# A change to a kernel

A Trainium2 kernel in raw Bass. Each change is traced through the code before it is run; then its result is given, and at the end why.

## The inputs

From the reference program:

~~~python
kernel_name = 'mk_flamingo_gated_d2_seqx_r8_0c19dd'
~~~

The reference program's inputs, by name, type and shape:

~~~text
x: float32 [16, 64, 256]
ctx_1024: float32 [16, 64, 128]
mask_BxS2_bf1: bool [16, 64]
g_xattn: float32 [2]
g_ffn: float32 [2]
L0_xattn_Wq: float32 [256, 2048]
L0_xattn_Wk: float32 [128, 2048]
L0_xattn_Wv: float32 [128, 2048]
L0_xattn_Wo: float32 [2048, 256]
L0_xattn_gq: float32 [128]
L0_xattn_gk: float32 [128]
L0_ffn_weight: float32 [256, 256]
L0_ffn_scale: float32 [256]
L1_xattn_Wq: float32 [256, 2048]
L1_xattn_Wk: float32 [128, 1024]
L1_xattn_Wv: float32 [128, 1024]
L1_xattn_Wo: float32 [2048, 256]
L1_ffn_Wq: float32 [256, 256]
L1_ffn_Wk: float32 [256, 256]
L1_ffn_Wv: float32 [256, 256]
L1_ffn_Wo: float32 [256, 256]
L1_ffn_w_ln1: float32 [256]
L1_ffn_w_ln2: float32 [256]
L1_ffn_Wr: float32 [8, 256]
L1_ffn_Wg: float32 [8, 512, 256]
L1_ffn_Wu: float32 [8, 512, 256]
L1_ffn_Wd: float32 [8, 256, 512]
~~~

## The kernel

This version passes the check below. Parts that the changes do not touch are left out, as marked.

~~~python
from contextlib import ExitStack
import concourse.bass as bass
from concourse import mybir
F32 = mybir.dt.float32
F32R = mybir.dt.float32r
BF16 = mybir.dt.bfloat16
I32 = mybir.dt.int32
U32 = mybir.dt.uint32
U8 = mybir.dt.uint8
ALU = mybir.AluOpType
ACT = mybir.ActivationFunctionType
AX = mybir.AxisListType
P = 128
NB, SQ, DM = 16, 64, 256
CD, HD = 128, 128
NH, NKV = 16, 8
NT = NB * SQ // P
KC = DM // P
HALF = NB * SQ // 2
PAIRS = NH // 2
UNITS = 2 * PAIRS
NE, INTER = 8, 512
IC = INTER // P
AH, AD = 16, 16
BANK = 512
BIG = 1e30
EPS = 1e-5
SMALL = 9 * 16
def build(nc, a):
    with ExitStack() as ctx:
        def sb(name, shape, dt=F32):
            return ctx.enter_context(nc.sbuf_tensor(name, shape, dt))
        def sem(name):
            return ctx.enter_context(nc.semaphore(name))
        x_res = sb("x_res", [P, NT, DM])
        ctxT = sb("ctxT", [P, NB * SQ])
        ctx_tok = sb("ctx_tok", [P, NT, CD])
        reg_a = sb("reg_a", [P, 4096])
# ... lines 39 to 44 left out
        kT = sb("kT", [P, 2048])
        probs = sb("probs", [P, NB, SQ])
        probsT = sb("probsT", [P, 4, 2, P])
        ident = sb("ident", [P, P])
        swap = sb("swap", [P, P])
        causal = sb("causal", [P, SQ], BF16)
        ident_b = sb("ident_b", [P, P], BF16)
        head_mask = sb("head_mask", [P, 8])
        mask_add = sb("mask_add", [P, NB, SQ], BF16)
        mask_any = sb("mask_any", [P, NB])
        gates = sb("gates", [P, 4])
# ... lines 56 to 74 left out
        row_max, row_sum, row_rec = (sb(n, [P, 2, AH]) for n in ("row_max", "row_sum", "row_rec"))
# ... lines 76 to 84 left out
        tiny = sb("tiny", [P, 12, NT])
        xT_h = sb("xT_h", [P, KC, NB * SQ], F32R)
        xT_l = sb("xT_l", [P, KC, NB * SQ], F32R)
        w_r = sb("w_r", [P, 6144], F32R)
        wr_r = sb("wr_r", [P, 2, KC, NE], F32R)
# ... lines 90 to 118 left out
        qT2 = qT[:, :].rearrange("p (k n) -> p k n", k=KC)
        kT2 = kT[:, :].rearrange("p (k n) -> p k n", k=KC)
        kexp = reg_e[:, :].rearrange("p (s b k n) -> p s b k n", s=2, b=2, k=KC)
        vexp = reg_d[:, :].rearrange("p (b n) -> p b n", b=NB)
        vexp_v = reg_d[:, :].rearrange("p (b g r d) -> p b g r d", b=NB, g=8, r=2)
# ... lines 124 to 137 left out
        psum = [ctx.enter_context(nc.psum_tensor(f"bank{i}", [P, BANK], F32)) for i in range(8)]
        Y = psum[0:4]
        R = psum[4:8]
        def y_tile(t):
            return Y[t // 2][:, DM * (t % 2):DM * (t % 2 + 1)]
        def f(ap):
            return ap.bitcast(F32)
# ... lines 145 to 148 left out
        S = {n: sem(n) for n in (
# ... lines 150 to 154 left out
            "aw_high", "aw_low", "qk2_mm", "q2", "k2", "v2_mm", "v2", "vs_mm", "vs_a", "vs_v",
            "kexp_v", "kexp_p", "s2_mm", "s2_row_max", "s2_sub", "s2_exp", "s2_rec", "x1", "pt2_mm", "pt2",
            "av2_mm", "h2", "hT_mm", "hT_high", "hT_low", "wo2_mm", "x2",
            "wr_high", "wr_low", "route_mm", "top_gap", "top_exp",
            "gu_high", "gu_low", "dn_high", "dn_low", "gu_mm", "silu", "prod", "act_high", "act_low", "y_mm", "y_added",
            "cw_now", "out_ready", "dve_step", "pool_step")}
        LAYER = ("wk_low", "proj", "squares", "sumsq", "sumsq_eps", "rnorm", "scaled", "qk_mm", "qk",
# ... lines 162 to 166 left out
            def __init__(self, eng, s):
                self.eng, self.s, self.n = eng, s, 0
            def __call__(self, ins):
                ins.then_inc(self.s, 1)
                self.n += 1
                self.eng.wait_ge(self.s, self.n)
        def v_parts(bank):
            return bank[:, :].rearrange("p (t g r d) -> p t g r d", t=2, g=8, r=2)
        def xT_half(part, k, hf):
            return part[:, k, HALF * hf:HALF * (hf + 1)]
        block = ctx.enter_context(nc.Block())
        @block.sync
        def _(sp):
            def load(name, dst, src):
                sp.dma_start(dst, src).then_inc(ld[name], 16)
# ... lines 182 to 190 left out
            load("wk0_rest", wk_raw[:, 512:2048], a["wk0"][:, 512:2048])
            for dst, src in ((gates[:, :], a["gates"].unsqueeze(0).broadcast_to([P, 4])),
                             (causal[:, :], a["c_causal"]),
                             (ident_b[:, :], a["c_ident_b"]), (head_mask[:, :], a["c_heads"]),
                             (iota8[:, :], a["c_iota"]), (swap[:, :], a["c_swap"]), (w_ln[:, :, :], a["w_ln"]),
                             (ffn_scale[:, :], a["ffn_scale"].unsqueeze(0).broadcast_to([P, DM])),
                             (mask_u8[:, :], a["mask"].unsqueeze(0).broadcast_to([P, NB * SQ]))):
                load("small", dst, src)
            load("wr", wr_raw[:, :, :], a["wr"])
# ... lines 200 to 222 left out
            def __init__(self, i, c):
                self.i, self.c = i, c
            def at(self, off):
                return Unit(self.i, self.c + off)
            def there(self):
                return not isinstance(self.i, int) or 0 <= 2 * self.i + self.c < UNITS
            def count(self, per, k):
                return self.i * (2 * per) + (self.c * per + k)
            def after_zero(self, per, k):
                return not isinstance(self.i, int) or self.count(per, k) > 0
            def half(self):
                return self.c % 2
            def first(self):
                return isinstance(self.i, int) and 2 * self.i + self.c in (0, 1)
        def step_is(n, k):
            return isinstance(n.i, int) and 2 * n.i + n.c == k
        def pair_there(j):
            return not isinstance(j, int) or 0 <= j < PAIRS
        def aw_part(n):
            part = {2: 0, 3: 1}.get(2 * n.i + n.c) if isinstance(n.i, int) else None
            if part is None:
                return None
            w = slice(2 * part, 2 * part + 2)
            return part, aw[:, w, 0, :], aw[:, w, 1, :], attn_raw.rearrange("p (w n) -> p w n", w=4)[:, w, :]
        def vo_turn(n, j):
            g = 3 * (2 * n.i + n.c + 2) + j if isinstance(n.i, int) else -1
            return g if j < 3 and 0 <= g < PAIRS else None
        def pipeline(eng, step, lead):
            if lead == 3:
                step(Unit(-2, 1))
            for i in (-1, 0, 1):
                for c in (0, 1):
                    step(Unit(i, c))
            with eng.Fori(2, PAIRS - 2) as i:
                for c in (0, 1):
                    step(Unit(i, c))
            for i in (PAIRS - 2, PAIRS - 1, PAIRS):
                for c in (0, 1):
                    step(Unit(i, c))
        @block.tensor
        def _(pe):
            def split_mm(out, lh, ll, rh, rl, start, stop):
                pe.matmul(out, lh, rh, start=start, stop=False, skip_group_check=True)
                pe.matmul(out, lh, rl, start=False, stop=False, skip_group_check=True)
                return pe.matmul(out, ll, rh, start=False, stop=stop, skip_group_check=True)
            def x_transposes(norm, halves=(0, 1), banks=R):
                for hf in halves:
                    for k in range(KC):
                        for t in range(4):
                            pe.wait_ge(S["normed"], 8 * norm + 4 * hf + t + 1)
                            ins = pe.transpose(banks[2 * hf + k][:, P * t:P * (t + 1)],
                                               nb[:, 4 * hf + t, P * k:P * (k + 1)], ident[:, :])
                        ins.then_inc(S["xT_mm"], 1)
            pe.wait_ge(ld["ident"], 16)
            x_transposes(0)
            def probs_T(L, n, bank):
                pe.wait_ge(L["prob"], n.count(1, 1))
                for j in range(4):
                    b = 8 * n.half() + 2 * j
                    ins = pe.transpose(bank[:, P * j:P * (j + 1)],
                                       probs[:, b:b + 2, :].rearrange("p b k -> p (b k)"), ident[:, :])
                ins.then_inc(L["pt_mm"], 1)
            def attend(L, n, part, bank):
                pe.wait_ge(L["pt_a"], n.count(1, 1))
                pe.wait_ge(L["pt_v"], n.count(1, 1))
                for jj in range(2):
                    j = 2 * part + jj
                    ins = pe.matmul(bank[:, 256 * jj:256 * (jj + 1)], ctx_tok[:, 4 * n.half() + j, :],
                                    probsT[:, j, :, :].rearrange("p b (h q) -> p h b q", h=2), start=True, stop=True)
                ins.then_inc(L["av_mm"], 1)
            def project_out(L, n, tiles):
                pe.wait_ge(L["ac_low"], n.count(2, 2))
                pe.wait_ge(L["vo_low"], n.i + (n.c // 2 + 1))
                for j in tiles:
                    t = 4 * n.half() + j
                    for hh in range(2):
                        ins = split_mm(y_tile(t), ac_h[:, hh, t, :], ac_l[:, hh, t, :], vo_h[:, hh, :], vo_l[:, hh, :],
                                       start=n.first() and t % 2 == 0 and hh == 0, stop=False)
                if tiles[-1] == 3:
                    ins.then_inc(L["o_mm"], 1)
            def project_qk(u, j, bank):
                t = 4 * u.half() + j
                if j == 0:
                    pe.wait_ge(L0["w_low"], u.i + (u.c // 2 + 1))
                    pe.wait_ge(L0["wk_low"], u.i + (u.c // 2 + 1))
                for k in range(KC):
                    split_mm(bank[:, 0:256], xT_h[:, k, P * t:P * (t + 1)], xT_l[:, k, P * t:P * (t + 1)],
                             wq_h[:, k, :], wq_l[:, k, :], k == 0, k == KC - 1)
                split_mm(bank[:, 256:512], ctxT_h[:, P * t:P * (t + 1)], ctxT_l[:, P * t:P * (t + 1)],
                         wk_h, wk_l, True, True).then_inc(L0["proj"], 1)
            def qk_T(u, j, bank):
                pe.wait_ge(L0["scaled"], u.count(4, j + 1))
                for g in range(4):
                    ins = pe.transpose(bank[:, P * g:P * (g + 1)], raw[:, j, g, :], ident[:, :])
                ins.then_inc(L0["qk_mm"], 1)
# ... lines 318 to 330 left out
            def step0(n):
# ... lines 332 to 373 left out
                if u2.there():
                    if u3.there():
                        pe.wait_ge(L0["squares"], u3.count(4, 1))
                    else:
                        pe.wait_ge(L0["sub"], u1.count(1, 1))
                    qk_T(u2, 3, R[0])
# ... lines 380 to 403 left out
            def m1_product(g):
                for k in range(KC):
                    for hh in range(2):
                        o = P * (2 * k + hh)
                        w = DM * (2 * g + hh) + P * k
                        ins = pe.matmul(R[g % 4][:, o:o + P], wq_raw[:, w:w + P], wk1T[:, CD * g:CD * (g + 1)],
                                        start=True, stop=True)
                ins.then_inc(S["m1_mm"], 1)
# ... lines 412 to 429 left out
            for g in range(PAIRS):
                pe.wait_ge(*((S["m1"], g + 5) if g < 4 else (S["vo1"], g - 3)))
                for hh in range(2):
                    h = 2 * g + hh
# ... lines 434 to 438 left out
            def project_t(u, hh, bank):
                if hh == 0:
                    pe.wait_ge(L1["w_low"], u.i + (u.c // 2 + 1))
                for k in range(KC):
                    ins = split_mm(bank[:, :], wq_h[:, k, P * hh:P * (hh + 1)], wq_l[:, k, P * hh:P * (hh + 1)],
                                   xT_half(xT_h, k, u.half()), xT_half(xT_l, k, u.half()), k == 0, k == KC - 1)
                ins.then_inc(L1["proj"], 1)
            def step1(n):
                u1, u2, um = n.at(1), n.at(2), n.at(-1)
                B = [R[(2 * n.half() + k) % 4] for k in range(4)]
                if u1.there():
                    pe.wait_ge(L1["qk"], u1.count(2, 2))
                    for j in range(4):
                        for b in range(2):
                            t = 4 * u1.half() + j
                            ins = pe.matmul(B[0][:, 64 * (2 * j + b):64 * (2 * j + b + 1)],
                                            qT_v[:, t, b, :, :].rearrange("p h q -> p (h q)"),
                                            ctxT[:, SQ * (2 * t + b):SQ * (2 * t + b + 1)], start=True, stop=True)
                    ins.then_inc(L1["scores"], 1)
                if u2.there():
                    project_t(u2, 0, B[1])
                if n.there():
                    if um.there():
                        pe.wait_ge(L1["ac_low"], um.count(2, 1))
                    probs_T(L1, n, B[2])
                if um.there():
                    project_out(L1, um, (0, 1))
                if u2.there():
                    if step_is(n, -2):
                        x_transposes(2, (1,))
                        pe.wait_ge(S["xT_low"], 12)
                    project_t(u2, 1, B[3])
                if n.there():
                    if u1.there():
                        pe.wait_ge(L1["masked"], u1.count(1, 1))
                    attend(L1, n, 0, B[0])
                    if u2.there():
                        pe.wait_ge(L1["qk"], u2.count(2, 1))
                    attend(L1, n, 1, B[1])
                if um.there():
                    project_out(L1, um, (2, 3))
            pe.wait_ge(S["xT_low"], 10)
            pipeline(pe, step1, 2)
            x_transposes(3, (0,))
            pe.wait_ge(S["aw_low"], 2)
            for hf in range(2):
                pe.wait_ge(S["xT_low"], 12 + 2 * hf + 2)
                for w in range(2):
                    if hf == 0 and w == 1:
                        x_transposes(3, (1,))
                    for oc in range(KC):
                        bank = (Y, R)[hf][2 * w + oc]
                        for k in range(KC):
                            ins = split_mm(bank[:, :], aw_h[:, w, k, P * oc:P * (oc + 1)],
                                           aw_l[:, w, k, P * oc:P * (oc + 1)],
                                           xT_half(xT_h, k, hf), xT_half(xT_l, k, hf), k == 0, k == KC - 1)
                        ins.then_inc(S["qk2_mm"], 1)
            def self_scores(t):
                pe.wait_ge(S["kexp_v"], t + 1)
                pe.wait_ge(S["kexp_p"], t + 1)
                pe.wait_ge(S["q2"], 2 * (t // 4) + 2)
                if t >= 2:
                    pe.wait_ge(S["s2_sub"], t - 1)
                for oc in range(KC):
                    bank = Y[2 * (t % 2) + oc]
                    pe.matmul(bank[:, :], ident_b[:, :], causal[:, :].unsqueeze(1).broadcast_to([P, 8, SQ]),
                              start=True, stop=False, skip_group_check=True)
                    for b in range(2):
                        c = SQ * (2 * t + b)
                        ins = pe.matmul(bank[64 * b:64 * (b + 1), :], qT2[:, oc, c:c + SQ],
                                        kexp[:, t % 2, b, oc, :], start=False, stop=True, skip_group_check=True)
                ins.then_inc(S["s2_mm"], 1)
            pe.wait_ge(ld["small"], SMALL)
            self_scores(0)
            for g in range(4):
                pe.wait_ge(*((S["q2"], 3 + g) if g < 2 else (S["k2"], 1 + g)))
                for tt in range(2):
                    c = P * (2 * g + tt)
                    for k in range(KC):
                        ins = split_mm(R[g][:, DM * tt:DM * (tt + 1)], xT_h[:, k, c:c + P], xT_l[:, k, c:c + P],
                                       aw_h[:, 2, k, :], aw_l[:, 2, k, :], k == 0, k == KC - 1)
                ins.then_inc(S["v2_mm"], 1)
                if g == 1:
                    self_scores(1)
            for g in range(4):
                pe.wait_ge(S["v2"], g + 1)
                pe.matmul(R[g][:, :], swap[:, :], v_sb[:, 2 * g:2 * g + 2, :].rearrange("p t n -> p (t n)"),
                          start=True, stop=True).then_inc(S["vs_mm"], 1)
            pe.wait_ge(S["vs_a"], 4)
            pe.wait_ge(S["vs_v"], 4)
            def self_out(t):
                pe.wait_ge(S["h2"], t + 1)
                if t >= 1:
                    pe.wait_ge(S["x2"], t)
                for k in range(KC):
                    ins = pe.transpose(R[3][:, P * k:P * (k + 1)], nb[:, t, P * k:P * (k + 1)], ident[:, :])
                ins.then_inc(S["hT_mm"], 1)
            def self_proj(t):
                pe.wait_ge(S["hT_low"], t + 1)
                for k in range(KC):
                    ins = split_mm(R[3][:, DM:2 * DM], hT_h[:, t, k, :], hT_l[:, t, k, :],
                                   aw_h[:, 3, k, :], aw_l[:, 3, k, :], k == 0, k == KC - 1)
                ins.then_inc(S["wo2_mm"], 1)
# ... lines 542 to 567 left out
            def gate_up(u, chunks=range(IC)):
                for ic in chunks:
                    pe.wait_ge(S["gu_low"], u.i * IC + (u.c // 2 * IC + ic + 1))
                    if u.after_zero(4, ic - 1):
                        pe.wait_ge(S["prod"], u.count(4, ic - 1))
                    for m in range(2):
                        for k in range(KC):
                            ins = split_mm(R[2 * (ic % 2) + m][:, :], gu_h[:, ic, m, k, :], gu_l[:, ic, m, k, :],
                                           xT_half(xT_h, k, u.half()), xT_half(xT_l, k, u.half()), k == 0, k == KC - 1)
                        ins.then_inc(S["gu_mm"], 1)
            def down(u):
                pe.wait_ge(S["dn_low"], u.i + 1)
                pe.wait_ge(S["act_low"], u.count(4, 4))
                if u.after_zero(4, -4):
                    pe.wait_ge(S["y_added"], u.count(4, -4))
                for j in range(4):
                    t = 4 * u.half() + j
                    for ic in range(IC):
                        ins = split_mm(y_tile(t), hx_h[:, u.half(), ic, P * j:P * (j + 1)],
                                       hx_l[:, u.half(), ic, P * j:P * (j + 1)], dn_h[:, ic, :], dn_l[:, ic, :],
                                       ic == 0, ic == IC - 1)
                    ins.then_inc(S["y_mm"], 1)
# ... lines 590 to 619 left out
        def _(act):
            def copy(out, in_, scale=None):
                if scale is None:
                    return act.activation(out, in_, ACT.Copy)
                return act.activation(out, in_, ACT.Copy, scale=scale)
            def load(name, dst, src):
                act.dma_start(dst, src).then_inc(ld[name], 16)
            def x_high(turn, w=None, halves=(0, 1), banks=R):
                for hf in halves:
                    for k in range(KC):
                        act.wait_ge(S["xT_mm"], 4 * turn + 2 * hf + k + 1)
                        copy(xT_half(xT_h, k, hf), banks[2 * hf + k][:, :],
                             None if w is None else w_ln[:, w, k:k + 1]).then_inc(S["xT_high"], 1)
            load("ctx", ctxT[:, :], a["ctxT"])
            load("gqk", gq_gk[:, :], a["gqk"])
# ... lines 635 to 637 left out
            def vo_out(n, j):
                g = vo_turn(n, j)
                if g is not None:
                    act.wait_ge(S["vo0_mm"], g + 1)
                    copy(vo0[:, 512 * g:512 * (g + 1)], Y[g % 4][:, :]).then_inc(S["vo0"], 1)
            def vo_high(L, src, n):
                if n.c == 1 and pair_there(n.i):
                    if not isinstance(n.i, int) or n.i > 0:
                        act.wait_ge(L["o_mm"], n.i * 2)
                    copy(vo_h.rearrange("p h n -> p (h n)"), src[:, bass.ds(n.i * 512, 512)]).then_inc(L["vo_high"], 1)
            def split_exp(L, u1):
                act.wait_ge(L["sub"], u1.count(1, 1))
                p = probs[:, 8 * u1.half():8 * u1.half() + 8, :]
                act.activation(p, p, ACT.Exp, scale=float(HD) ** -0.5).then_inc(L["exp"], 1)
            def probs_T(L, n, bank):
                act.wait_ge(L["pt_mm"], n.count(1, 1))
                copy(probsT[0:64, :, 0, :], bank[0:64, :].rearrange("p (j n) -> p j n", j=4)).then_inc(L["pt_a"], 1)
            def attended(L, n, part, bank):
                act.wait_ge(L["av_mm"], n.count(2, part + 1))
                t = 4 * n.half() + 2 * part
                copy(ac_h[:, :, t:t + 2, :].rearrange("p h t n -> p t h n"),
                     bank[:, :].rearrange("p (t h n) -> p t h n", t=2, h=2)).then_inc(L["ac_high"], 1)
            def w_high0(j):
                if isinstance(j, int) and j == 0:
                    act.wait_ge(ld["wq0"], 16)
                    act.wait_ge(ld["wk0"], 16)
                if isinstance(j, int) and j == 2:
                    act.wait_ge(ld["wq0_rest"], 16)
                    act.wait_ge(ld["wk0_rest"], 16)
                copy(w_r[:, 0:512], wq_raw[:, bass.ds(j * 512, 512)])
                copy(wk_h, wk_raw[:, bass.ds(j * 256, 256)]).then_inc(L0["w_high"], 1)
            def step0(n):
                u1, u2, u3 = n.at(1), n.at(2), n.at(3)
                def take(j, bank):
                    act.wait_ge(L0["proj"], u3.count(4, j + 1))
                    copy(raw[:, j, :, :].rearrange("p g d -> p (g d)"), bank[:, :])
                    if u3.after_zero(4, j - 1):
                        act.wait_ge(L0["sumsq"], u3.count(4, j - 1))
                    act.activation(squares[:, j % 2, :, :].rearrange("p g d -> p (g d)"), bank[:, :],
                                   ACT.Square, scale=float(HD) ** -0.5).then_inc(L0["squares"], 1)
                def qk_out(j, bank):
                    act.wait_ge(L0["qk_mm"], u2.count(4, j + 1))
                    t = 4 * u2.half() + j
                    for g, dst, scale in ((0, qT_v, gqk[:, 0:1]), (1, kT_v, None)):
                        ins = copy(dst[:, t, :, :, :].rearrange("p b h q -> p h b q"),
                                   bank[:, 256 * g:256 * (g + 1)].rearrange("p (h b q) -> p h b q", h=2, b=2), scale)
                    ins.then_inc(L0["qk"], 1)
# ... lines 685 to 723 left out
            def m1_out(g):
                act.wait_ge(S["m1_mm"], g + 1)
                copy(m1[:, 512 * g:512 * (g + 1)], R[g % 4][:, :]).then_inc(S["m1"], 1)
            def w_high1(j):
                copy(w_r[:, 0:512], m1[:, bass.ds(j * 512, 512)]).then_inc(L1["w_high"], 1)
            def ffn_tanh(hf):
                act.wait_ge(S["ffn_len"], hf + 1)
                act.activation(tiny[:, 2, 4 * hf:4 * hf + 4], tiny[:, 1, 4 * hf:4 * hf + 4],
                               ACT.Tanh).then_inc(S["ffn_tanh"], 1)
# ... lines 733 to 749 left out
            def step1(n):
                u1, u2, um = n.at(1), n.at(2), n.at(-1)
                B = [R[(2 * n.half() + k) % 4] for k in range(4)]
                vo_high(L1, vo1, n)
                def t_out(hh, bank):
                    act.wait_ge(L1["proj"], u2.count(2, hh + 1))
                    t = 4 * u2.half()
                    copy(qT_v[:, t:t + 4, :, hh, :].rearrange("p t b q -> p (t b) q"),
                         bank[:, :].rearrange("p (tb q) -> p tb q", q=SQ)).then_inc(L1["qk"], 1)
                if u2.there():
                    t_out(0, B[1])
# ... lines 761 to 779 left out
            for hf in range(2):
                for oc in range(KC):
                    act.wait_ge(S["qk2_mm"], 4 * hf + oc + 1)
                    copy(qT2[:, oc, HALF * hf:HALF * (hf + 1)], (Y, R)[hf][oc][:, :]).then_inc(S["q2"], 1)
            def self_exp(t):
                act.wait_ge(S["s2_sub"], t + 1)
                act.activation(probs2[:, t % 2, :], probs2[:, t % 2, :], ACT.Exp,
                               scale=float(AD) ** -0.5).then_inc(S["s2_exp"], 1)
# ... lines 788 to 806 left out
            def rms_normed(hf):
                act.wait_ge(S["rstd"], 2 * 4 + hf + 1)
                for t in range(4 * hf, 4 * hf + 4):
                    copy(nb[:, t, :], x1[:, t, :], rstd[:, t:t + 1]).then_inc(S["normed"], 1)
# ... lines 811 to 825 left out
                def silu(ic):
                    act.wait_ge(S["gu_mm"], u.count(8, 2 * ic + 1))
                    if u.after_zero(4, ic - 1):
                        act.wait_ge(S["prod"], u.count(4, ic - 1))
                    act.activation(silu_buf[:, ic % 2, :], R[2 * (ic % 2)][:, :], ACT.Silu).then_inc(S["silu"], 1)
                def high(ic):
                    act.wait_ge(S["prod"], u.count(4, ic + 1))
                    copy(hx_h[:, u.half(), ic, :], prod_buf[:, ic, :]).then_inc(S["act_high"], 1)
                    if splits:
                        act.wait_ge(S["gu_mm"], u.count(8, 2 * ic + 2))
                        if ic == 0:
                            act.wait_ge(ld["gu"], u.i * 16 + 32)
                        copy(w_r[:, 512 * ic:512 * (ic + 1)], gu_raw[:, 512 * ic:512 * (ic + 1)]).then_inc(S["gu_high"], 1)
# ... lines 839 to 845 left out
            def down_high(e):
                act.wait_ge(ld["dn"], e * 16 + 16)
                if not isinstance(e, int) or e > 0:
                    act.wait_ge(S["y_mm"], e * 8)
                copy(w_r[:, 4096:5120], dn_raw).then_inc(S["dn_high"], 1)
            def top_exp():
                act.wait_ge(S["top_gap"], 1)
                act.activation(tiny[:, 1, :], tiny[:, 0, :], ACT.Exp).then_inc(S["top_exp"], 1)
# ... lines 854 to 864 left out
        def _(dve):
            link = Chain(dve, S["dve_step"])
            def norm_stats(hf, src):
                for t in range(4 * hf, 4 * hf + 4):
                    ins = dve.bn_stats(bn6[:, t, :], src[:, t, :])
                link(ins)
                for t in range(4 * hf, 4 * hf + 4):
                    ins = dve.bn_aggr(mean_var[:, t, :], bn6[:, t, :])
                ins.then_inc(S["stats"], 1)
            def normalise(hf, src, dst, scale=rstd):
                for t in range(4 * hf, 4 * hf + 4):
                    dve.tensor_scalar(dst[:, t, :], src[:, t, :], mean_var[:, t, 0:1], scale[:, t:t + 1],
                                      ALU.subtract, ALU.mult).then_inc(S["normed"], 1)
            def x_low(turn, w=None, halves=(0, 1), banks=R):
                for hf in halves:
                    for k in range(KC):
                        dve.wait_ge(S["xT_high"], 4 * turn + 2 * hf + k + 1)
                        bank = banks[2 * hf + k][:, :]
                        if w is None:
                            ins = dve.tensor_tensor(xT_half(xT_l, k, hf), bank, f(xT_half(xT_h, k, hf)), ALU.subtract)
                        else:
                            ins = dve.scalar_tensor_tensor(out=xT_half(xT_l, k, hf), in0=bank, scalar=w_ln[:, w, k:k + 1],
                                                           in1=f(xT_half(xT_h, k, hf)), op0=ALU.mult, op1=ALU.subtract)
                        ins.then_inc(S["xT_low"], 1)
            def norm_in(turn, before, scale=rstd, ready=None, w=None):
                sem, base = ready or (S["rstd"], 2 * turn)
                before(0)
                norm_stats(0, x_res)
                before(1)
                dve.wait_ge(sem, base + 1)
                normalise(0, x_res, nb, scale)
                norm_stats(1, x_res)
                x_low(turn, w, (0,))
                dve.wait_ge(sem, base + 2)
                normalise(1, x_res, nb, scale)
                x_low(turn, w, (1,))
            def add_gated(L, g):
                def go(hf):
                    dve.wait_ge(L["o_mm"], UNITS - 1 + hf)
                    for t in range(4 * hf, 4 * hf + 4):
                        ins = dve.scalar_tensor_tensor(out=x_res[:, t, :], in0=y_tile(t), scalar=tgates[:, g:g + 1],
                                                       in1=x_res[:, t, :], op0=ALU.mult, op1=ALU.add)
                    link(ins)
                return go
            norm_in(0, lambda hf: dve.wait_ge(ld[f"x{hf}"], 16))
            dve.wait_ge(ld["gqk"], 16)
            dve.tensor_tensor(gqk[:, :], gq_gk[:, 0:1], gq_gk[:, 1:2], ALU.mult).then_inc(S["gqk"], 1)
            dve.wait_ge(S["zeroed"], 1)
            def sub_max(L, u1, src):
                c = u1.half()
                dve.tensor_reduce(smax[:, c, :], src, AX.X, ALU.max).then_inc(L["smax"], 1)
                dve.wait_ge(L["smax"], u1.count(1, 1))
                dve.tensor_tensor(probs[:, 8 * c:8 * c + 8, :], src,
                                  smax[:, c, :].unsqueeze(2).broadcast_to([P, 8, SQ]), ALU.subtract).then_inc(L["sub"], 1)
            def sum_exp(L, u1):
                c = u1.half()
                dve.wait_ge(L["exp"], u1.count(1, 1))
                dve.tensor_reduce(ssum[:, c, :], probs[:, 8 * c:8 * c + 8, :], AX.X, ALU.add).then_inc(L["ssum"], 1)
                dve.wait_ge(L["ssum"], u1.count(1, 1))
            def probs_T(L, n, bank):
                dve.wait_ge(L["pt_mm"], n.count(1, 1))
                dve.tensor_copy(probsT[64:128, :, 1, :],
                                bank[64:128, :].rearrange("p (j n) -> p j n", j=4)).then_inc(L["pt_v"], 1)
            def attended(L, n, part, bank):
                dve.wait_ge(L["ac_high"], n.count(2, part + 1))
                t = 4 * n.half() + 2 * part
                dve.tensor_tensor(ac_l[:, :, t:t + 2, :].rearrange("p h t n -> p t h n"),
                                  bank[:, :].rearrange("p (t h n) -> p t h n", t=2, h=2),
                                  f(ac_h[:, :, t:t + 2, :]).rearrange("p h t n -> p t h n"),
                                  ALU.subtract).then_inc(L["ac_low"], 1)
            def wk_low(j):
                dve.wait_ge(L0["w_high"], j + 1)
                dve.tensor_tensor(wk_l, wk_raw[:, bass.ds(j * 256, 256)], f(wk_h), ALU.subtract).then_inc(L0["wk_low"], 1)
            def step0(n):
                u1, u2, u3 = n.at(1), n.at(2), n.at(3)
                def sum_squares(u, j):
                    dve.wait_ge(L0["squares"], u.count(4, j + 1))
                    dve.tensor_reduce(sumsq[:, j, :], squares[:, j % 2, :, :], AX.X, ALU.add).then_inc(L0["sumsq"], 1)
                def scale(u, j):
                    dve.wait_ge(L0["rnorm"], u.count(2, j // 2 + 1))
                    dve.tensor_tensor(raw[:, j, :, :], raw[:, j, :, :],
                                      rnorm[:, j, :].unsqueeze(2).broadcast_to([P, 4, HD]),
                                      ALU.mult).then_inc(L0["scaled"], 1)
                if u1.there():
                    dve.wait_ge(L0["scores"], u1.count(1, 1))
# ... lines 950 to 977 left out
                if step_is(n, 3):
# ... lines 979 to 981 left out
                    dve.tensor_scalar(mask_add[:, :, :].rearrange("p b k -> p (b k)"), mask_u8[:, :], 1.0, BIG,
                                      ALU.subtract, ALU.mult).then_inc(S["mask_add"], 1)
            pipeline(dve, step0, 3)
            dve.wait_ge(S["gates"], 1)
            norm_in(1, add_gated(L0, 0))
            def add_ffn(hf):
# ... lines 988 to 993 left out
                dve.wait_ge(S["ffn_tanh"], hf + 1)
                link(dve.tensor_tensor(v[6], v[2], v[5], ALU.mult))
                link(dve.tensor_tensor(v[7], v[6], v[3], ALU.mult))
                link(dve.tensor_scalar(v[7], v[7], 1e-7, None, ALU.max))
                link(dve.reciprocal(v[8], v[7]))
                link(dve.tensor_scalar(v[8], v[8], 0.99, 1.0, ALU.mult, ALU.min))
                link(dve.scalar_tensor_tensor(out=v[10], in0=v[8], scalar=tgates[:, 2:3], in1=v[6],
                                              op0=ALU.mult, op1=ALU.mult))
                for t in range(4 * hf, 4 * hf + 4):
                    ins = dve.scalar_tensor_tensor(out=x_res[:, t, :], in0=y_tile(t), scalar=tiny[:, 10, t:t + 1],
                                                   in1=x_res[:, t, :], op0=ALU.mult, op1=ALU.add)
                link(ins)
            norm_in(2, add_ffn)
            def step1(n):
                u1, u2 = n.at(1), n.at(2)
                B = [R[(2 * n.half() + k) % 4] for k in range(4)]
# ... lines 1010 to 1019 left out
                if u1.there():
# ... lines 1021 to 1023 left out
                    dve.tensor_tensor(srec[:, c, :], srec[:, c, :], mask_any[:, 8 * c:8 * c + 8],
                                      ALU.mult).then_inc(L1["srec"], 1)
                if n.there():
                    attended(L1, n, 0, B[0])
                    attended(L1, n, 1, B[1])
            pipeline(dve, step1, 2)
            norm_in(3, add_gated(L1, 1), rms_rstd, (S["rms_rstd"], 0), 0)
            def key_blocks(t):
                if t >= 2:
                    dve.wait_ge(S["s2_mm"], t - 1)
                for oc in range(KC):
                    c = SQ * 2 * t
                    ins = dve.tensor_tensor(kexp[:, t % 2, 0, oc, :].rearrange("p (h k) -> p h k", h=8),
                                            kT2[:, oc, c:c + SQ].unsqueeze(1).broadcast_to([P, 8, SQ]),
                                            head_mask[:, :].unsqueeze(2).broadcast_to([P, 8, SQ]), ALU.mult)
                ins.then_inc(S["kexp_v"], 1)
            def self_softmax(t):
                p = probs2[:, t % 2, :].rearrange("p (h k) -> p h k", k=SQ)
                scores = [Y[2 * (t % 2) + oc][:, :].rearrange("p (h k) -> p h k", k=SQ) for oc in range(KC)]
                dve.wait_ge(S["s2_mm"], t + 1)
                for oc in range(KC):
                    ins = dve.tensor_reduce(row_max[:, t % 2, 8 * oc:8 * oc + 8], scores[oc], AX.X, ALU.max)
                ins.then_inc(S["s2_row_max"], 1)
                dve.wait_ge(S["s2_row_max"], t + 1)
                if t >= 2:
                    dve.wait_ge(S["pt2_mm"], t - 1)
                for oc in range(KC):
                    ins = dve.tensor_tensor(p[:, 8 * oc:8 * oc + 8, :], scores[oc],
                                            row_max[:, t % 2, 8 * oc:8 * oc + 8].unsqueeze(2).broadcast_to([P, 8, SQ]),
                                            ALU.subtract)
                ins.then_inc(S["s2_sub"], 1)
            def self_sum(t):
                p = probs2[:, t % 2, :].rearrange("p (h k) -> p h k", k=SQ)
                dve.wait_ge(S["s2_exp"], t + 1)
                link(dve.tensor_reduce(row_sum[:, t % 2, :], p, AX.X, ALU.add))
                dve.reciprocal(row_rec[:, t % 2, :], row_sum[:, t % 2, :]).then_inc(S["s2_rec"], 1)
            for hf in range(2):
                for oc in range(KC):
                    dve.wait_ge(S["qk2_mm"], 4 * hf + 2 + oc + 1)
                    dve.tensor_copy(kT2[:, oc, HALF * hf:HALF * (hf + 1)], (Y, R)[hf][2 + oc][:, :]).then_inc(S["k2"], 1)
                dve.wait_ge(S["k2"], 2 * hf + 2)
                if hf == 0:
                    key_blocks(0)
                    key_blocks(1)
            self_softmax(0)
            dve.wait_ge(S["zeroed"], 3)
            self_sum(0)
            for g in range(4):
                dve.wait_ge(S["vs_mm"], g + 1)
                dve.tensor_copy(vexp_v[64:128, 4 * g:4 * g + 3:2, :, 1, :],
                                v_parts(R[g])[64:128, :, :, 1, :]).then_inc(S["vs_v"], 1)
            key_blocks(2)
            def self_add(t):
                dve.wait_ge(S["wo2_mm"], t + 1)
                dve.wait_ge(S["x1"], t // 4 + 1)
                dve.tensor_tensor(x1[:, t, :], R[3][:, DM:2 * DM], x1[:, t, :], ALU.add).then_inc(S["x2"], 1)
                dve.wait_ge(S["x2"], t + 1)
                link(dve.bn_stats(bn6[:, t, :], x1[:, t, :]))
                link(dve.bn_aggr(mean_var[:, t, :], bn6[:, t, :]))
                if t % 4 == 3:
                    m, v = mean_var[:, t - 3:t + 1, 0], mean_var[:, t - 3:t + 1, 1]
                    link(dve.tensor_tensor(m, m, m, ALU.mult))
                    dve.tensor_tensor(v, v, m, ALU.add).then_inc(S["stats"], 1)
            for t in range(NT + 1):
                if t + 1 < NT:
                    self_softmax(t + 1)
                if t >= 1:
                    dve.wait_ge(S["hT_high"], t)
                    dve.tensor_tensor(hT_l[:, t - 1, :, :].rearrange("p k n -> p (k n)"), R[3][:, 0:DM],
                                      f(hT_h[:, t - 1, :, :].rearrange("p k n -> p (k n)")),
                                      ALU.subtract).then_inc(S["hT_low"], 1)
                if t < NT:
                    dve.wait_ge(S["av2_mm"], t + 1)
                    dve.tensor_tensor(nb[:, t, :].rearrange("p (h d) -> p h d", h=AH),
                                      R[2][:, 0:DM].rearrange("p (h d) -> p h d", h=AH),
                                      row_rec[:, t % 2, :].unsqueeze(2).broadcast_to([P, AH, AD]),
                                      ALU.mult).then_inc(S["h2"], 1)
                if t + 1 < NT:
                    self_sum(t + 1)
                if 1 <= t < NT:
                    self_add(t - 1)
                if t + 3 < NT:
                    key_blocks(t + 3)
            dve.wait_ge(S["wr_high"], 1)
            dve.tensor_tensor(wr_l, wr_raw[:, :, :], f(wr_h), ALU.subtract).then_inc(S["wr_low"], 1)
            x_low(4, 1, (0,), Y)
            self_add(NT - 1)
            def top_two():
                dve.wait_ge(S["route_mm"], 1)
                both = Y[3][:, 0:2 * NT * NE].rearrange("p (t s e) -> p t s e", t=NT, s=2)
                link(dve.tensor_copy(logits[:, :, :], both[:, :, 0, :]))
                link(dve.tensor_tensor(logits[:, :, :], both[:, :, 1, :], logits[:, :, :], ALU.add))
                for t in range(NT):
                    ins = dve.max(top8[:, t, :], logits[:, t, :])
                link(ins)
                for t in range(NT):
                    ins = dve.max_index(top8_at[:, t, :], top8[:, t, :], logits[:, t, :])
                link(ins)
                link(dve.tensor_copy(top_at[:, :, :], top8_at[:, :, 0:2]))
                dve.tensor_tensor(tiny[:, 0, :], top8[:, :, 1], top8[:, :, 0], ALU.subtract).then_inc(S["top_gap"], 1)
            def expert_weights():
                dve.wait_ge(S["top_exp"], 1)
                link(dve.tensor_scalar(tiny[:, 2, :], tiny[:, 1, :], 1.0, None, ALU.add))
                link(dve.reciprocal(tiny[:, 3, :], tiny[:, 2, :]))
                link(dve.tensor_tensor(tiny[:, 4, :], tiny[:, 1, :], tiny[:, 3, :], ALU.mult))
                for j in range(2):
                    link(dve.tensor_tensor(chosen[:, j, :, :], iota8[:, :].unsqueeze(2).broadcast_to([P, NE, NT]),
                                           top_at[:, :, j].unsqueeze(1).broadcast_to([P, NE, NT]), ALU.is_equal))
                    link(dve.tensor_tensor(chosen[:, j, :, :], chosen[:, j, :, :],
                                           tiny[:, 3 + j, :].unsqueeze(1).broadcast_to([P, NE, NT]), ALU.mult))
                link(dve.tensor_tensor(cw[:, :].rearrange("p (e t) -> p e t", e=NE), chosen[:, 0, :, :], chosen[:, 1, :, :],
                                       ALU.add))
            def products(u, between=None):
                def product(ic):
                    dve.wait_ge(S["silu"], u.count(4, ic + 1))
                    dve.wait_ge(S["gu_mm"], u.count(8, 2 * ic + 2))
                    if u.after_zero(4, ic - 3):
                        dve.wait_ge(S["act_low"], u.count(4, ic - 3))
                    dve.tensor_tensor(prod_buf[:, ic, :], R[2 * (ic % 2) + 1][:, :], silu_buf[:, ic % 2, :],
                                      ALU.mult).then_inc(S["prod"], 1)
                def low(ic):
                    dve.wait_ge(S["act_high"], u.count(4, ic + 1))
                    dve.tensor_tensor(hx_l[:, u.half(), ic, :], prod_buf[:, ic, :], f(hx_h[:, u.half(), ic, :]),
                                      ALU.subtract).then_inc(S["act_low"], 1)
                for ic in range(IC):
                    product(ic)
                    if ic >= 1:
# ... lines 1151 to 1154 left out
            def add_expert(u):
                if u.half() == 0:
                    dve.tensor_copy(cw_now[:, :], cw[:, bass.ds(u.i * NT, NT)]).then_inc(S["cw_now"], 1)
                    dve.wait_ge(S["cw_now"], u.i + 1)
                for j in range(4):
                    t = 4 * u.half() + j
                    dve.wait_ge(S["y_mm"], u.count(4, j // 2 * 2 + 2))
                    dve.scalar_tensor_tensor(out=x1[:, t, :], in0=y_tile(t), scalar=cw_now[:, t:t + 1],
                                             in1=x1[:, t, :], op0=ALU.mult, op1=ALU.add).then_inc(S["y_added"], 1)
            products(Unit(0, 0), lambda: x_low(4, 1, (1,), Y))
            top_two()
# ... lines 1166 to 1177 left out
            for hf in range(2):
                for t in range(4 * hf, 4 * hf + 4):
                    ins = dve.scalar_tensor_tensor(out=nb[:, t, :], in0=x1[:, t, :], scalar=tgates[:, 3:4],
                                                   in1=x_res[:, t, :], op0=ALU.mult, op1=ALU.add)
                ins.then_inc(S["out_ready"], 1)
        @block.gpsimd
        def _(pool):
            def rstd_of(k, halves=(0, 1)):
                for hf in halves:
                    s = slice(4 * hf, 4 * hf + 4)
                    pool.wait_ge(S["stats"], 2 * k + hf + 1)
                    pool.tensor_scalar(var_eps[:, s], mean_var[:, s, 1], EPS, None, ALU.add).then_inc(S["var_eps"], 1)
                    pool.wait_ge(S["var_eps"], 2 * k + hf + 1)
                    pool.tensor_tensor(rstd[:, s], var_eps[:, s], neg_half[:, 0:4], ALU.pow).then_inc(S["rstd"], 1)
# ... lines 1192 to 1199 left out
            def probabilities(L, u1):
                c = u1.half()
                pool.wait_ge(L["srec"], u1.count(1, 1))
                p = probs[:, 8 * c:8 * c + 8, :]
                pool.tensor_tensor(p, p, srec[:, c, :].unsqueeze(2).broadcast_to([P, 8, SQ]),
                                   ALU.mult).then_inc(L["prob"], 1)
            def vo_low(L, src, n):
                if n.c == 1 and pair_there(n.i):
                    pool.wait_ge(L["vo_high"], n.i + 1)
                    pool.tensor_tensor(vo_l.rearrange("p h n -> p (h n)"), src[:, bass.ds(n.i * 512, 512)],
                                       f(vo_h.rearrange("p h n -> p (h n)")), ALU.subtract).then_inc(L["vo_low"], 1)
            def w_low0(j):
                pool.wait_ge(L0["w_high"], j + 1)
                pool.tensor_tensor(w_r[:, 512:1024], wq_raw[:, bass.ds(j * 512, 512)], f(w_r[:, 0:512]),
                                   ALU.subtract).then_inc(L0["w_low"], 1)
            def step0(n):
                u1, u3 = n.at(1), n.at(3)
                def norms(j):
                    pool.wait_ge(L0["sumsq"], u3.count(4, j + 2))
                    pool.tensor_tensor(sumsq_eps[:, j:j + 2, :].rearrange("p j g -> p (j g)"),
                                       sumsq[:, j:j + 2, :].rearrange("p j g -> p (j g)"), eps8[:, :],
                                       ALU.add).then_inc(L0["sumsq_eps"], 1)
                    pool.wait_ge(L0["sumsq_eps"], u3.count(2, j // 2 + 1))
                    pool.tensor_tensor(rnorm[:, j:j + 2, :].rearrange("p j g -> p (j g)"),
                                       sumsq_eps[:, j:j + 2, :].rearrange("p j g -> p (j g)"), neg_half[:, 0:8],
                                       ALU.pow).then_inc(L0["rnorm"], 1)
# ... lines 1226 to 1237 left out
            def w_low1(j):
                pool.wait_ge(L1["w_high"], j + 1)
                pool.tensor_tensor(w_r[:, 512:1024], m1[:, bass.ds(j * 512, 512)], f(w_r[:, 0:512]),
                                   ALU.subtract).then_inc(L1["w_low"], 1)
            pool.wait_ge(ld["wf"], 16)
            wf_k = wf_raw.rearrange("p (k n) -> p k n", k=KC)
            pool.tensor_tensor(wf_k, wf_k, ffn_scale[:, :].unsqueeze(1).broadcast_to([P, KC, DM]),
                               ALU.mult).then_inc(S["wf_scaled"], 1)
            rstd_of(1, (0,))
            pool.wait_ge(S["wf_high"], 1)
            pool.tensor_tensor(w_r[:, 5120:5632], wf_raw, f(w_r[:, 4608:5120]), ALU.subtract).then_inc(S["wf_low"], 1)
            rstd_of(1, (1,))
            for hf in range(2):
                s = slice(4 * hf, 4 * hf + 4)
                pool.wait_ge(S["ffn_sumsq"], 4 * hf + 4)
                pool.tensor_tensor(tiny[:, 3, s], tiny[:, 0, s], pos_half[:, 0:4], ALU.pow).then_inc(S["ffn_len0"], 1)
            w_low1(0)
            rstd_of(2)
            def step1(n):
                u1 = n.at(1)
                vo_low(L1, vo1, n)
                if u1.there():
                    probabilities(L1, u1)
                if n.c == 1 and pair_there(n.i + 2):
                    w_low1(n.i + 2)
                if aw_part(n):
                    part, high, low, raw_w = aw_part(n)
                    pool.wait_ge(S["aw_high"], part + 1)
                    pool.tensor_tensor(low, raw_w, f(high), ALU.subtract).then_inc(S["aw_low"], 1)
            pipeline(pool, step1, 2)
            pool.memset(reg_d[:, 0:2048], 0.0).then_inc(S["zeroed"], 1)
            pool.memset(reg_d[:, 2048:4096], 0.0).then_inc(S["zeroed"], 1)
            for hf in range(2):
                s = slice(4 * hf, 4 * hf + 4)
                pool.wait_ge(S["stats"], 2 * 3 + hf + 1)
                pool.tensor_scalar(rms_var[:, s], mean_var[:, s, 1], 1.0 + EPS, EPS * EPS, ALU.mult,
                                   ALU.add).then_inc(S["rms_var"], 1)
                pool.wait_ge(S["rms_var"], hf + 1)
                pool.tensor_tensor(rms_rstd[:, s], rms_var[:, s], neg_half[:, 0:4], ALU.pow).then_inc(S["rms_rstd"], 1)
            rstd_of(3)
            def key_blocks(t):
                if t % 4 == 0:
                    pool.wait_ge(S["k2"], 2 * (t // 4) + 2)
                if t >= 2:
                    pool.wait_ge(S["s2_mm"], t - 1)
                for oc in range(KC):
                    c = SQ * (2 * t + 1)
                    ins = pool.tensor_tensor(kexp[:, t % 2, 1, oc, :].rearrange("p (h k) -> p h k", h=8),
                                             kT2[:, oc, c:c + SQ].unsqueeze(1).broadcast_to([P, 8, SQ]),
                                             head_mask[:, :].unsqueeze(2).broadcast_to([P, 8, SQ]), ALU.mult)
                ins.then_inc(S["kexp_p"], 1)
            def gate_up_low(j, ic):
                pool.wait_ge(S["gu_high"], j * IC + (ic + 1))
                s = slice(512 * ic, 512 * (ic + 1))
                pool.tensor_tensor(w_r[:, 2048 + 512 * ic:2048 + 512 * (ic + 1)], gu_raw[:, s], f(w_r[:, s]),
                                   ALU.subtract).then_inc(S["gu_low"], 1)
            def down_low(e):
                pool.wait_ge(S["dn_high"], e + 1)
                pool.tensor_tensor(w_r[:, 5120:6144], dn_raw, f(w_r[:, 4096:5120]), ALU.subtract).then_inc(S["dn_low"], 1)
            key_blocks(0)
            key_blocks(1)
            key_blocks(2)
            for hf in range(2):
                pool.wait_ge(S["rstd"], 2 * 3 + hf + 1)
                for t in range(4 * hf, 4 * hf + 4):
                    ins = pool.tensor_scalar(x1[:, t, :], x_res[:, t, :], mean_var[:, t, 0:1], rstd[:, t:t + 1],
                                             ALU.subtract, ALU.mult)
                ins.then_inc(S["x1"], 1)
            for t in range(NT - 1):
                if t + 3 < NT:
                    key_blocks(t + 3)
                if t < IC:
                    gate_up_low(0, t)
                if t == 4:
                    rstd_of(4, (0,))
            rstd_of(4, (1,))
            with pool.Fori(0, NE - 1) as e:
                down_low(e)
                for ic in range(IC):
                    gate_up_low(e + 1, ic)
            down_low(NE - 1)
def kernel(x, ctx_1024, mask_BxS2_bf1, g_xattn, g_ffn, L0_xattn_Wq, L0_xattn_Wk, L0_xattn_Wv, L0_xattn_Wo,
           L0_xattn_gq, L0_xattn_gk, L0_ffn_weight, L0_ffn_scale, L1_xattn_Wq, L1_xattn_Wk, L1_xattn_Wv, L1_xattn_Wo,
           L1_ffn_Wq, L1_ffn_Wk, L1_ffn_Wv, L1_ffn_Wo, L1_ffn_w_ln1, L1_ffn_w_ln2, L1_ffn_Wr, L1_ffn_Wg, L1_ffn_Wu,
           L1_ffn_Wd):
    import ml_dtypes
    import numpy as np
    import concourse.bacc as bacc
    from concourse import mybir as mb
    from concourse.bass_utils import run_bass_kernel_spmd
    def arr(v):
        return np.asarray(v)
    def rows(w, chunks):
        return arr(w).reshape(chunks, 128, -1).transpose(1, 0, 2)
    def inner_first(w, heads):
        return arr(w).reshape(arr(w).shape[0], heads, 128).transpose(2, 1, 0)
# ... lines 1334 to 1340 left out
    data = {
# ... lines 1342 to 1360 left out
        "c_iota": np.tile(np.arange(8, dtype=np.float32), (128, 1)),
# ... lines 1362 to 1364 left out
    for name, v in data.items():
        v = np.ascontiguousarray(v)
        arrays["in_" + name] = v
        aps[name] = nc.dram_tensor("in_" + name, v.shape, mb.dt.from_np(v.dtype), kind="ExternalInput").ap()
    aps["out"] = nc.dram_tensor("out_x", (1024, 256), mb.dt.float32, kind="ExternalOutput").ap()
# ... lines 1370 to 1373 left out
~~~

## The check

Each version is built for the chip and then run in the instruction-level simulator with its race detector on. The run must end, and the outputs must be finite and agree with the reference within bounds. A version can fail by a data race, a semaphore race, a deadlock, NaN or inf, wrong values, a read of memory that it has not written, or a refusal by the build. The simulator fills memory that was never written with NaN and refuses most reads of bytes that still belong to an earlier tile.

## Change 1, to the kernel above

~~~diff
--- before.py
+++ after.py
@@ -494,7 +494,7 @@
                                            xT_half(xT_h, k, hf), xT_half(xT_l, k, hf), k == 0, k == KC - 1)
                         ins.then_inc(S["qk2_mm"], 1)
             def self_scores(t):
-                pe.wait_ge(S["kexp_v"], t + 1)
+                pe.wait_ge(S["kexp_v"], min(t + 1, 3))
                 pe.wait_ge(S["kexp_p"], t + 1)
                 pe.wait_ge(S["q2"], 2 * (t // 4) + 2)
                 if t >= 2:
@@ -1098,12 +1098,10 @@
                                       R[2][:, 0:DM].rearrange("p (h d) -> p h d", h=AH),
                                       row_rec[:, t % 2, :].unsqueeze(2).broadcast_to([P, AH, AD]),
                                       ALU.mult).then_inc(S["h2"], 1)
+                if 1 <= t < NT:
+                    self_add(t - 1)
                 if t + 1 < NT:
                     self_sum(t + 1)
-                if 1 <= t < NT:
-                    self_add(t - 1)
-                if t + 3 < NT:
-                    key_blocks(t + 3)
             dve.wait_ge(S["wr_high"], 1)
             dve.tensor_tensor(wr_l, wr_raw[:, :, :], f(wr_h), ALU.subtract).then_inc(S["wr_low"], 1)
             x_low(4, 1, (0,), Y)
@@ -1280,11 +1278,12 @@
                     pool.wait_ge(S["k2"], 2 * (t // 4) + 2)
                 if t >= 2:
                     pool.wait_ge(S["s2_mm"], t - 1)
-                for oc in range(KC):
-                    c = SQ * (2 * t + 1)
-                    ins = pool.tensor_tensor(kexp[:, t % 2, 1, oc, :].rearrange("p (h k) -> p h k", h=8),
-                                             kT2[:, oc, c:c + SQ].unsqueeze(1).broadcast_to([P, 8, SQ]),
-                                             head_mask[:, :].unsqueeze(2).broadcast_to([P, 8, SQ]), ALU.mult)
+                for b in (1,) if t < 3 else (0, 1):
+                    for oc in range(KC):
+                        c = SQ * (2 * t + b)
+                        ins = pool.tensor_tensor(kexp[:, t % 2, b, oc, :].rearrange("p (h k) -> p h k", h=8),
+                                                 kT2[:, oc, c:c + SQ].unsqueeze(1).broadcast_to([P, 8, SQ]),
+                                                 head_mask[:, :].unsqueeze(2).broadcast_to([P, 8, SQ]), ALU.mult)
                 ins.then_inc(S["kexp_p"], 1)
             def gate_up_low(j, ic):
                 pool.wait_ge(S["gu_high"], j * IC + (ic + 1))
~~~

### Trace

1. The diff, hunk by hunk.
 - PE `self_scores`: the `kexp_v` threshold becomes `min(t + 1, 3)`. The operands, banks Y and the other waits stay.
 - DVE main loop: `self_add(t - 1)` moves ahead of `self_sum(t + 1)`, and `key_blocks(t + 3)` goes. Touched: `kexp` b=0 for t = 3..7, `kexp_v`, and the order of `x2`, `s2_rec`, `stats` and `dve_step` increments.
 - Pool `key_blocks`: for t >= 3 it writes b = 0 and b = 1 of `kexp[:, t % 2]`, four instructions instead of two, with one `kexp_p` increment on the last.

2. Counts of `kexp_v`. DVE still calls `key_blocks(0)`, `key_blocks(1)` after the first half of K, and `key_blocks(2)` before the loop: three increments. PE waits for 1, 2, 3, 3, 3, 3, 3, 3 at t = 0..7. Every threshold is reachable, and for t = 0, 1, 2 it is the old value. `kexp_p` receives eight increments: three before `x1`, then t + 3 = 3..7 for loop trips 0..4. PE waits for 1..8. These counts match.

3. Who writes kexp b=0 for t >= 3? Pool does, with `c = SQ * (2 * t + b)`. At t=3, b=0: columns 384..448, slot 1. The old DVE form used `c = SQ * 2 * t` = 384, so the data agree. At t=7, b=1: column 960..1024, within the 1024 columns of each `kT2` chunk. Both oc values are written for each b. `ins` is the last of four, b=1 and oc=1. Does one increment cover all four? Each Q7 core handles its own partitions in turn, and an instruction completes only when all cores are done. A core cannot finish its part of the fourth before its parts of the first three, so completion of the fourth covers them. The four outputs are disjoint and none reads another, so no Pool-to-Pool data dependency is added among them. The operands are SBUF only, legal for GpSimd.

4. Are the `kT2` columns ready for Pool? t=3 ends at column 512, in half 0; `k2 >= 2` was waited on at t=0. At t=4 the test `t % 4 == 0` gives `k2 >= 4` before columns 512 and up. For t = 5..7 the same wait lies earlier on Pool. Closed by `pool.wait_ge(S["k2"], 2 * (t // 4) + 2)`.

5. Slot reuse across engines: slot 1, b=0 was written by DVE at t=1 and is now rewritten by Pool at t=3. Pool waits `s2_mm >= 2`, which `self_scores(1)` raises after its reads of the slot, and that call itself waited `kexp_v >= 2`. Slot 0 at t=4: `s2_mm >= 3`, from `self_scores(2)`, which waited `kexp_v >= 3`. Middle trip t=5: `s2_mm >= 4`, after scores 3 read slot 1. Last, t=7: `s2_mm >= 6`. Both write-after-write and write-after-read are ordered through PE.

6. Does the Pool work make a new cycle? Pool already ran `key_blocks(t)` under the same waits and PE already waited `kexp_p`. No wait is added on Pool, and one dependency on DVE is dropped. `gate_up_low(0, t)` keeps its place between key blocks. `x1` is still produced before trip 0. `rstd_of(4, (0,))` still follows `key_blocks(7)`, with `stats` from `self_add(3)`; `key_blocks(7)` needs only `s2_mm >= 6`. No new cycle there.

7. The removed DVE block took one wait, `s2_mm >= t + 2` for block t + 3. `self_softmax(t + 1)` in the same trip already waits `s2_mm >= t + 2`. Nothing is lost by that.

8. The swap: can `self_add(t - 1)` wait on something needing `self_sum(t + 1)`? It needs `wo2_mm >= t`, from `self_proj(t - 1)`, which needs `hT_low >= t`, made by DVE earlier in the same trip. It also needs `x1`, made by Pool. At t=1: `hT_low` 1, then `wo2_mm` 1, then `x2` 1. A cycle would need PE to queue an instruction waiting on `s2_rec` t + 2 ahead of `self_proj(t - 1)`. The PE calling loop lies in lines 542 to 567, left out, so this cannot be excluded outright; no printed line makes it.

9. Does the swap remove an own-engine wait? `h2(t)` reads `row_rec[:, t % 2, :]`, written by the reciprocal of `self_sum(t)`. After `self_sum(t + 1)` in trips 0..5, the next trip runs `self_softmax(t + 2)`, whose `dve.wait_ge(S["s2_row_max"], t + 3)` is met by a later DVE instruction, and the queue is strict FIFO. At t=6 the old order put `self_add(5)` and its links after `self_sum(7)`. Now only the `hT_high >= 7` wait, the `hT_l` subtraction and `av2_mm >= 8` stand between the reciprocal and `h2(7)`.

10. Is `h2(7)` then unordered? The Trainium skill (VectorE) says DRAIN alone does not make a same-engine read after write safe; a semaphore or one intervening DVE op removes the measured staleness. The `hT_l` subtraction intervenes on the chip, though the race detector may want a semaphore path. The reciprocal increments `s2_rec`, and no printed line waits on it, while DVE's and Pool's sides of this stage are printed whole. If it has a waiter, that is in the left-out PE or ACT lines that lead to `av2_mm`; then `av2_mm >= 8` orders `h2(7)`. The lines that would settle it are left out, so this stays a risk and not a finding.

11. Other effects of the moved `self_add`: R[3] columns 256..512 are read after `wo2_mm`, and PE rewrites the bank only after `self_out` sees `x2`. `bn6`, `mean_var` and `x1` are untouched by `self_sum`. `link` counts its own instructions in program order, so the reordered links keep matching values. `row_sum` is still read behind a link.

12. Weighing. The transfer of key blocks is sound in counts, columns and slot reuse. The riskiest new access is Pool's write of `kexp` b=0 at t=3 and 4 over DVE's data, closed by `pool.wait_ge(S["s2_mm"], t - 1)`. Two residual risks come from the swap: first a deadlock if PE takes tile t + 1 behind `s2_rec` before `self_proj(t - 1)`, then a race on `row_rec` at t=7 if `av2_mm` does not cover `s2_rec`. Neither is established by printed lines, so the forecast is a pass with moderate confidence.

Verdict before the run: it passes the check (chance of passing: 66 in 100).

### Result

The version failed with a data race.

~~~text
RaceCondition: Single-core race (core 0)
READ(row_rec) without proper synchronization with prior op WRITE(row_rec) which is DVE instruction #651, but this READ is only synchronized with DVE instructions through #650.
Prior Instruction I-5749 : DVE Reciprocal wait:S[dve_step]>=51 out=[dt.float32@row_rec_set+16:[[32, 128], [1, 16]]] in=[dt.float32@row_sum_set+16:[[32, 128], [1, 16]]]  update:S[s2_rec]++1
Current Instruction I-5753 : DVE TensorTensor wait:S[av2_mm]>=8 out=[dt.float32@norm_buf_set+1792:[[2048, 128], [1, 256]]] in=[dt.float32@bank6_set:[[512, 128], [1, 256]], dt.float32@row_rec_set+16:[[32, 128], [1, 16], [0, 16]]] op=AluOpType.mult  update:S[h2]++1
~~~

## Trying a fix

Steps 9 and 10 already name this race. `I-5749`, DVE instruction #651, is the reciprocal of `self_sum(7)`; `I-5753` is the multiply of `h2(7)`, synchronized only through #650. The repair must supply a wait on `s2_rec` before that read.

~~~diff
--- before.py
+++ after.py
@@ -1094,4 +1094,5 @@
                                       ALU.subtract).then_inc(S["hT_low"], 1)
                 if t < NT:
+                    dve.wait_ge(S["s2_rec"], t + 1)
                     dve.wait_ge(S["av2_mm"], t + 1)
                     dve.tensor_tensor(nb[:, t, :].rearrange("p (h d) -> p h d", h=AH),
~~~

`self_sum(t)` raises `s2_rec` to t + 1 on its reciprocal, and it precedes `h2(t)` on DVE in every trip, t = 0 and t = 7 included. The new wait therefore orders the read and cannot deadlock, provided no left-out line touches the count. The Pool key blocks and the moved `self_add` stay. A second fault hidden behind the first is the remaining risk; the traced counts and slots make it small. Chance of passing: 90 in 100.

The patched version passed the check.

The pass confirms that a semaphore wait on the reciprocal closes the race, with the moved key blocks and the swap kept; the patched version was not run on a chip. This cures the fault. For t = 0 to 6 a softmax wait already gave the order; only t = 7 needed it. The cause's "must supply a wait on `s2_rec`" is too strong: a `link` on the reciprocal, or the old order of `self_sum` and `self_add`, would also supply it.

## Why change 1 failed

The deciding rule behind the message is that a same-engine read after write needs an explicit drain or a semaphore path. Before the change, `self_add(5)` after `self_sum(7)` gave one: its `dve.wait_ge(S["x2"], t + 1)` is met by a later DVE instruction.

On a chip (not run) the Trainium skill on VectorE says that DRAIN alone is not enough but that one intervening DVE op removed the measured staleness. The `hT_l` subtraction is such an op, so likely only the checker objects.

The trace in hindsight. Steps 9 and 10 reached the exact pair. Step 10 then let the hope that `av2_mm >= 8` might cover `s2_rec` stand, and step 12 forecast a pass on it. The printed code spoke against that: `row_rec` is read only by DVE's `h2`, after the PE product, so PE and ACT have no data reason to wait for the reciprocal. No printed wait of the kernel names `s2_rec`, though an unseen one could not be excluded outright.

Step 12 ranked a deadlock ahead of the race. The patched version keeps the same swap and ends, so that cycle does not exist in it. The counts in steps 2 to 7 hold.

To carry over. When a block with own-engine waits is moved ahead of a Vector write, list the later reads that those waits covered, and check the last trip, where a guarded stage that gave another wait no longer runs. An intervening Vector op may suffice on the chip by the skill's measurement, but this checker wants a semaphore path or an explicit drain.
